# A change to a kernel

A Trainium2 kernel in raw Bass. Each change is traced through the code before it is run; then its result is given, and at the end why.

## The inputs

From the reference program:

~~~python
kernel_name = 'mk_conv_attn_hybrid_d4_conv_nchw384_r4_535f80'
~~~

The reference program's inputs, by name, type and shape:

~~~text
x: float32 [16, 96, 16, 16]
L0_conv_w_qkv: float32 [288, 96]
L0_conv_w_dw: float32 [288, 1, 3, 3]
L0_conv_w_proj: float32 [96, 96]
L0_conv_temperature: float32 [1, 8, 1, 1]
L1_conv_pw_w: float32 [96, 96]
L1_conv_pw_g: float32 [96]
L1_conv_pw_b: float32 [96]
L1_conv_pw_m: float32 [96]
L1_conv_pw_v: float32 [96]
L1_conv_dwk_w: float32 [96, 1, 13, 13]
L1_conv_dwk_g: float32 [96]
L1_conv_dwk_b: float32 [96]
L1_conv_dwk_m: float32 [96]
L1_conv_dwk_v: float32 [96]
L1_conv_dw1_w: float32 [96]
L1_conv_dw1_g: float32 [96]
L1_conv_dw1_b: float32 [96]
L1_conv_dw1_m: float32 [96]
L1_conv_dw1_v: float32 [96]
L2_attn_qkv_w: float32 [288, 96]
L2_attn_proj_w: float32 [96, 96]
L2_attn_proj_b: float32 [96]
L2_attn_temperature: float32 [6, 1, 1]
L2_ffn_gate_w: float32 [96, 4]
L2_ffn_gate_b: float32 [4]
L2_ffn_w1: float32 [4, 96, 384]
L2_ffn_b1: float32 [4, 384]
L2_ffn_w2: float32 [4, 384, 96]
L2_ffn_b2: float32 [4, 96]
L3_attn_w_qkv: float32 [96, 288]
L3_attn_w_proj: float32 [96, 96]
L3_attn_b_proj: float32 [96]
L3_ffn_gate_w: float32 [96, 4]
L3_ffn_gate_b: float32 [4]
L3_ffn_w1: float32 [4, 96, 384]
L3_ffn_b1: float32 [4, 384]
L3_ffn_w2: float32 [4, 384, 96]
L3_ffn_b2: float32 [4, 96]
~~~

## The kernel

This version passes the check below. Parts that the changes do not touch are left out, as marked.

~~~python
from contextlib import ExitStack
import concourse.bass as bass
from concourse import mybir
F32 = mybir.dt.float32
BF16 = mybir.dt.bfloat16
ALU = mybir.AluOpType
ACT = mybir.ActivationFunctionType
AX = mybir.AxisListType
P = 128
B, C, HH, WW = 16, 96, 16, 16
N = HH * WW
T = B * N
NT = T // P
TPI = N // P
PAIRS = B // 2
GN_CH = 3
CA_H, CA_D = 8, 12
H, D = 6, 16
VD = D + 1
E, HID = 4, 384
# ... lines 21 to 44 left out
class Link:
    def __init__(self, eng, sem, base=0):
        self.eng, self.sem, self.base, self.n = eng, sem, base, 0
    def __call__(self, ins):
        self.n += 1
        ins.then_inc(self.sem, 1)
        self.eng.wait_ge(self.sem, self.base + self.n)
# ... lines 52 to 54 left out
    def sb(name, shape, dt=F32):
        return ctx.enter_context(nc.sbuf_tensor(name, shape, dt))
    m = Names()
    m.ps = ctx.enter_context(nc.psum_tensor("ps", [P, 8, 512], F32))
    m.ident = sb("ident", [P, P])
    m.ident_b = sb("ident_b", [P, P], BF16)
# ... lines 61 to 65 left out
    m.headmask = sb("headmask", [C, H])
    m.before = sb("before", [P, 4, E, E])
# ... lines 68 to 70 left out
    m.tok = sb("tok", [P, NT, C])
    m.chan = sb("chan", [C + 1, T])
    m.mv = sb("mv", [P, NT, 2])
# ... lines 74 to 89 left out
        f.gate = sb(f"gate{l}", [C + 1, E])
        f.w1 = sb(f"w1_{l}", [C, E, HID])
# ... lines 92 to 100 left out
    m.s_const, s_pool, s_vecT, s_vecS, s_rstd = (sem(n) for n in ("constants", "pool_own", "vectors_turned", "vectors_kept", "bn_rstd"))
# ... lines 102 to 176 left out
        def _(pe):
            pe.wait_ge(m.s_const, 1)
            pe.wait_ge(s_vec, 16 * n_vec)
            nc.tensor.transpose(m.ps[0:C, 0, 0:NV], m.vecrows[:, :], m.ident[0:NV, 0:NV]).then_inc(s_vecT, 1)
            pe.wait_ge(s_mat, 16 * 7)
            for k, f in enumerate(m.ffn):
                nc.tensor.transpose(m.ps[:, 1, 16 * k:16 * k + E * HC], f.b1rows[:, :],
                                    m.ident[0:E * HC, 0:E * HC]).then_inc(s_vecT, 1)
            pe.wait_ge(s_fold, 2)
            for k in range(NM):
                nc.tensor.transpose(m.ps[0:C + 1, 2 + k // 5, C * (k % 5):C * (k % 5 + 1)], m.raw[:, k, :],
                                    m.ident[0:C, 0:C]).then_inc(s_wps, 1)
# ... lines 189 to 227 left out
def channel_attention(nc, m, sem):
    s_st, s_gm, s_gdve, s_grs, s_xn = (sem(n) for n in ("gn_means", "gn_psum", "gn_dve", "gn_rstd", "gn_done"))
    s_qkv, s_raw, s_ss = (sem(n) for n in ("ca_qkv", "ca_qkv_kept", "ca_squares"))
    s_tap = [sem(f"ca_tap{t}") for t in range(3)]
    s_rn, s_qk, s_tr, s_trs, s_sc, s_nm, s_ex, s_at, s_ap, s_aps, s_out, s_x1, s_pw, s_rc = (sem(n) for n in (
        "ca_norms", "ca_scaled", "ca_turned", "ca_turned_kept", "ca_scores", "ca_max", "ca_exp", "ca_attn",
        "ca_attnproj", "ca_attnproj_kept", "ca_out", "ca_x1", "ca_pool", "ca_recip"))
    ps = m.ps
    with ExitStack() as ctx:
        def sb(name, shape, dt=F32):
            return ctx.enter_context(nc.sbuf_tensor(name, shape, dt))
        st = sb("gn_stats", [C, B, 6])
        mv = sb("gn_mv", [C, B, 2])
        gm = sb("gn_gm", [C, 4, B])
        xn = sb("gn_x", [C, B, N])
# ... lines 243 to 252 left out
        at = sb("ca_at", [C, 2, 2, C])
        apT = sb("ca_apT", [C, 2, C])
        with nc.Block() as block:
            @block.gpsimd
            def _(pool):
                pool.wait_ge(s_gdve, 5)
                pool.tensor_scalar(gm[:, 3, :], gm[:, 3, :], 1e-5, 0.0, ALU.add, ALU.add).then_inc(s_pw, 1)
                pool.wait_ge(s_pw, 1)
                pool.tensor_tensor(gm[:, 1, :], gm[:, 3, :], m.power[0:C, 0:B], ALU.pow).then_inc(s_grs, 1)
                pool.wait_ge(s_ss, 2 * B)
                pool.tensor_scalar(ss[:, :, :], ss[:, :, :], 1e-24, 1e-24, ALU.max, ALU.max).then_inc(s_pw, 1)
                pool.wait_ge(s_pw, 2)
                pool.tensor_tensor(rn[:, :, :].rearrange("p b t -> p (b t)"), ss[:, :, :].rearrange("p b t -> p (b t)"),
                                   m.power[0:C, 0:2 * B], ALU.pow).then_inc(s_pw, 1)
                pool.wait_ge(s_pw, 3)
                pool.tensor_scalar(rn[:, :, 0], rn[:, :, 0], m.vec[:, V_T0:V_T0 + 1], 1.0, ALU.mult, ALU.mult).then_inc(s_rn, 1)
            @block.tensor
            def _(pe):
# ... lines 271 to 305 left out
            def _(act):
# ... lines 307 to 340 left out
            def _(dve):
# ... lines 342 to 364 left out
                with dve.Fori(0, PAIRS) as i:
                    for u in range(2):
                        dve.wait_ge(s_raw, i * 4 + 2 * u + 2)
                        for n, (dy, dx) in enumerate(taps):
                            y0, y1, x0, x1 = max(0, -dy), HH - max(0, dy), max(0, -dx), WW - max(0, dx)
                            k = 3 * (dy + 1) + dx + 1
                            for t in range(3):
# ... lines 372 to 381 left out
                                ins = nc.vector.scalar_tensor_tensor(
# ... lines 383 to 385 left out
                with dve.Fori(0, PAIRS) as i:
# ... lines 387 to 400 left out
                    for u in range(2):
                        dve.wait_ge(s_out, i * 2 + u + 1 + 1)
                        nc.vector.tensor_tensor(m.x1[0:C, bass.ds((2 * i + u) * N, N)], ps[0:C, 6 + u, 0:N],
                                                m.x[:, bass.ds(2 * i + u, 1), :].rearrange("p b n -> p (b n)"), ALU.add).then_inc(s_x1, 1)
                dve.wait_ge(s_x1, B)
def large_conv(nc, m, sem):
    s_win = [sem(f"cv_windows{k}") for k in range(3)]
    s_zero, s_bias, s_pw, s_pwk, s_ct, s_cin = (sem(n) for n in (
        "cv_zeroed", "cv_bias", "cv_pointwise", "cv_pointwise_kept", "cv_turned", "cv_columns"))
    s_cv, s_gl, s_bt, s_btk, s_cm, s_cmk, s_tm, s_tmk, s_st, s_mv = (sem(n) for n in (
        "cv_conv", "cv_gelu", "cv_back", "cv_back_kept", "cv_chan", "cv_chan_kept", "cv_tok", "cv_tok_kept", "cv_stats", "cv_mv"))
    ps = m.ps
    SLOTS = 3
    with ExitStack() as ctx:
        def sb(name, shape, dt=F32):
            return ctx.enter_context(nc.sbuf_tensor(name, shape, dt))
        win = sb("cv_win", [P, SLOTS, CG, WIN])
        rows = sb("cv_rows", [P, 2, C, WW])
# ... lines 419 to 422 left out
        st = sb("cv_st", [P, NT, 6])
        def load_windows(sp, g, k):
            for c in range(CG):
                sp.dma_start(win[WW * c:WW * (c + 1), k, c, :],
                             bass.AP(m.lines_d.tensor, g * (CG * LINE) + c * LINE, [[KW, WW], [1, WIN]])).then_inc(s_win[k], 16)
        with nc.Block() as block:
            @block.sync
            def _(sp):
                for c in range(CG):
                    sp.dma_start(cb[WW * c:WW * (c + 1), :], bass.AP(m.bias_d.tensor, c, [[0, WW], [CG, G]]),
                                 allow_slow_non_contiguous=True).then_inc(s_bias, 16)
                sp.wait_ge(s_zero, 1)
                for k in range(SLOTS):
                    load_windows(sp, k, k)
                with sp.Fori(1, G // SLOTS) as i:
                    for k in range(SLOTS):
                        sp.wait_ge(s_cv, i * SLOTS + (k + 1 - SLOTS))
                        load_windows(sp, i * SLOTS + k, k)
            @block.gpsimd
            def _(pool):
                pool.memset(win[:, :, :, :], 0.0).then_inc(s_zero, 1)
            @block.tensor
            def _(pe):
# ... lines 446 to 450 left out
                for g in range(G):
# ... lines 452 to 455 left out
                    for h in range(2):
                        k = 2 * (g % 2) + h
                        nc.tensor.transpose(ps[:, g // 2 % 4, P * k:P * (k + 1)],
                                            rows[:, h, CG * g:CG * (g + 1), :].rearrange("p c x -> p (c x)"),
                                            m.ident[:, :]).then_inc(s_ct, 1)
                pe.wait_ge(s_cin, G // 2)
                with pe.Fori(0, G // SLOTS) as i:
                    for k in range(SLOTS):
# ... lines 464 to 466 left out
                        for n, j in enumerate(order):
                            y0, y1 = max(0, R - j), HH - max(0, j - R)
                            ins = nc.tensor.matmul(
# ... lines 470 to 473 left out
                        ins.then_inc(s_cv, 1)
                for g in range(G):
# ... lines 476 to 478 left out
                    for h in range(2):
                        k = 2 * h + g % 2
                        nc.tensor.transpose(ps[:, g // 2 % 4, P * k:P * (k + 1)], gl[:, g, h, :], m.ident[:, :]).then_inc(s_bt, 1)
                pe.wait_ge(s_btk, G // 2)
                for h in range(2):
                    for x in range(WW):
                        nc.tensor.transpose(ps[0:C, 4 * h + x // 4, P * (x % 4):P * (x % 4 + 1)], back[:, h, WW - 1 - x, :],
                                            m.ident[:, :]).then_inc(s_cm, 1)
                pe.wait_ge(s_cmk, 8)
                for t in range(NT):
                    nc.tensor.transpose(ps[:, t // 4, C * (t % 4):C * (t % 4 + 1)], m.chan[0:C, P * t:P * (t + 1)],
                                        m.ident[0:C, 0:C]).then_inc(s_tm, 1)
            @block.scalar
            def _(act):
                for s in (s_gl,):
                    act.sem_inc(s, 1)
                nc.scalar.preload_act_table(ACT.Gelu)
                for q in range(0, 8, 2):
                    act.wait_ge(s_pw, 4 * (q + 1))
                    nc.scalar.copy(rows[:, q // 4, :, 4 * (q % 4):4 * (q % 4 + 1)].rearrange("p c x -> p x c"),
                                   ps[:, q, 0:4 * C].rearrange("p (x c) -> p x c", c=C)).then_inc(s_pwk, 1)
                act.wait_ge(s_bias, 16 * CG)
                with act.Fori(0, G // SLOTS) as i:
                    for k in range(SLOTS):
                        act.wait_ge(s_cv, i * SLOTS + k + 1)
                        nc.scalar.activation(gl[:, bass.ds(i * SLOTS + k, 1), :, :].rearrange("p g h n -> p (g h n)"),
                                             ps[:, 4 + k, 0:B * HH], ACT.Gelu,
                                             bias=cb[:, bass.ds(i * SLOTS + k, 1)]).then_inc(s_gl, 1)
                for q in range(0, 8, 2):
                    act.wait_ge(s_cm, 4 * (q + 1))
                    nc.scalar.copy(m.chan[0:C, :].rearrange("c (h n x) -> c h x n", h=2, x=WW)[:, q // 4, 4 * (q % 4):4 * (q % 4 + 1), :],
                                   ps[0:C, q, :].rearrange("p (x n) -> p x n", x=4)).then_inc(s_cmk, 1)
                for q in range(0, 8, 2):
                    act.wait_ge(s_tm, 4 * (q + 1))
                    nc.scalar.copy(m.tok[:, 4 * q:4 * (q + 1), :].rearrange("p t c -> p (t c)"), ps[:, q, 0:4 * C]).then_inc(s_tmk, 1)
            @block.vector
            def _(dve):
# ... lines 516 to 522 left out
                for q in range(G // 2):
                    dve.wait_ge(s_bt, 4 * (q + 1))
                    for h in range(2):
                        ins = nc.vector.tensor_copy(
                            back[:, h, :, 2 * CG * q:2 * CG * (q + 1)].rearrange("p x c -> p c x"),
                            ps[:, q % 4, 2 * P * h:2 * P * (h + 1)].rearrange("p (c x) -> p c x", x=WW))
                    ins.then_inc(s_btk, 1)
                for q in range(1, 8, 2):
                    dve.wait_ge(s_cm, 4 * (q + 1))
                    nc.vector.tensor_copy(m.chan[0:C, :].rearrange("c (h n x) -> c h x n", h=2, x=WW)[:, q // 4, 4 * (q % 4):4 * (q % 4 + 1), :],
                                          ps[0:C, q, :].rearrange("p (x n) -> p x n", x=4)).then_inc(s_cmk, 1)
                for q in range(1, 8, 2):
                    dve.wait_ge(s_tm, 4 * (q + 1))
                    nc.vector.tensor_copy(m.tok[:, 4 * q:4 * (q + 1), :].rearrange("p t c -> p (t c)"), ps[:, q, 0:4 * C]).then_inc(s_tmk, 1)
                dve.wait_ge(s_tmk, 8)
                for t in range(NT):
                    nc.vector.bn_stats(st[:, t, :], m.tok[:, t, :]).then_inc(s_st, 1)
                dve.wait_ge(s_st, NT)
# ... lines 541 to 548 stand in the diff
    link(pool.tensor_tensor(v[:, 1, :], v[:, 0, :], m.power[:, 0:4], ALU.pow))
    pool.wait_ge(*s_free)
    alone(pool, m)
# ... lines 552 to 604 stand in the diff
                for u in range(2):
# ... lines 606 to 760 stand in the diff
        def sb(name, shape, dt=F32):
            return ctx.enter_context(nc.sbuf_tensor(f"ff{layer}_b_{name}", shape, dt))
        xn = sb("xn", [P, 4, C])
        v2 = sb("v2", [P, 2, 4])
        gs = sb("gs", [E, 2, Q])
        sc = sb("sc", [P, NT, E])
        pr = sb("pr", [P, NT, E])
# ... lines 768 to 770 left out
        gate = sb("gate", [P, NT, E])
        bias = sb("bias", [P, 2, 4, C])
        h = sb("h", [P, 2, HC, Q])
        st = sb("st", [P, 4, 6])
        mv = sb("mv", [P, 4, 2])
        fin = sb("fin", [P, 4, C])
        fT = sb("fT", [C, 2, Q])
# ... lines 778 to 793 stand in the diff
                    pool.sem_inc(s_bt, 1)
# ... lines 795 to 802 stand in the diff
                        ins = nc.tensor.transpose(ps[0:C, 0, P * t:P * (t + 1)], xn[:, t, :], m.ident[:, :])
# ... lines 804 to 810 stand in the diff
                    for t in range(4):
                        ins = nc.tensor.transpose(ps[:, 2, E * t:E * (t + 1)], gs[:, 0, P * t:P * (t + 1)], m.ident[0:E, 0:E])
                    ins.then_inc(s_gt, 1)
                def hidden(i, e):
                    for j in range(HC):
                        k = 3 * (e % 2) + j
                        if e >= 2:
# ... lines 818 to 824 stand in the diff
                    if e >= 2:
                        pe.wait_ge(s_ac, i * E + (e - 1) + 1)
                    else:
                        pe.wait_ge(s_ac, i * E + 1)
                    for t in range(4):
                        for j in range(HC):
# ... lines 831 to 842 stand in the diff
                    hidden(i, 2)
                    result(i, 1)
                    hidden(i, 3)
                    result(i, 2)
                    result(i, 3)
                    if last:
                        pe.wait_ge(s_ac, i * E + E + 1)
                        for t in range(4):
                            ins = nc.tensor.transpose(ps[0:C, 0, P * t:P * (t + 1)], fin[:, t, :], m.ident[:, :])
                        ins.then_inc(s_OT, 1)
# ... lines 853 to 868 stand in the diff
                            if j == 0:
                                act.wait_ge(s_Y, i * E + (e - 1) + 1) if e >= 2 else act.wait_ge(s_Y, i * E + 1)
# ... lines 871 to 896 stand in the diff
                own = pr[:, :, :].to_broadcast([P, NT, E, E])
                other = bass.AP(pr[:, :, :].tensor, pr[:, :, :].offset, [pr[:, :, :].ap[0], [E, NT], [0, E], [1, E]])
                before = m.before[:, 0, :, :].rearrange("p a b -> p (a b)")
                link(nc.vector.tensor_tensor(eq[:, :, :, :], other, own, ALU.is_equal))
                link(nc.vector.tensor_tensor(eq[:, :, :, :].rearrange("p t a b -> p t (a b)"), eq[:, :, :, :].rearrange("p t a b -> p t (a b)"),
                                             bass.AP(before.tensor, before.offset, [before.ap[0], [0, NT], [1, E * E]]), ALU.mult))
                link(nc.vector.tensor_tensor(gt[:, :, :, :], other, own, ALU.is_gt))
                link(nc.vector.tensor_tensor(gt[:, :, :, :], gt[:, :, :, :], eq[:, :, :, :], ALU.add))
                link(nc.vector.tensor_reduce(gate[:, :, :], gt[:, :, :, :], AX.X, ALU.add))
                link(nc.vector.scalar_tensor_tensor(gate[:, :, :], gate[:, :, :], 1.5, pr[:, :, :], ALU.is_lt, ALU.mult))
                link(nc.vector.tensor_reduce(one[:, 0, :], gate[:, :, :], AX.X, ALU.add))
                link(nc.vector.tensor_scalar(one[:, 1, :], one[:, 0, :], 1e-9, None, ALU.add))
# ... lines 909 to 940 stand in the diff
        token_attention(nc, m, sem, 2, [m.wT[0:C, M_QKV2 + t, :] for t in range(3)], m.wT[:, M_PROJ2, :])
        experts(nc, m, sem, 2, m.ffn[0])
        token_attention(nc, m, sem, 3, [m.qkv3[:, C * t:C * (t + 1)] for t in range(3)], m.proj3[:, :])
        experts(nc, m, sem, 3, m.ffn[1], out)
def kernel(**inputs):
    import numpy as np
    import concourse.bacc as bacc
# ... lines 948 to 950 left out
    for name in INS:
        arrays[f"in_{name}"] = np.ascontiguousarray(inputs[name])
        a[name] = nc.dram_tensor(f"in_{name}", arrays[f"in_{name}"].shape, F32, kind="ExternalInput").ap()
    out = nc.dram_tensor("out", (B, C, HH, WW), F32, kind="ExternalOutput").ap()
    program(nc, a, out)
    return run_bass_kernel_spmd(nc, [arrays], core_ids=[0]).results[0]["out"]
~~~

## The check

Each version is built for the chip and then run in the instruction-level simulator with its race detector on. The run must end, and the outputs must be finite and agree with the reference within bounds. A version can fail by a data race, a semaphore race, a deadlock, NaN or inf, wrong values, a read of memory that it has not written, or a refusal by the build. The simulator fills memory that was never written with NaN and refuses most reads of bytes that still belong to an earlier tile.

## Change 1, to the kernel above

~~~diff
--- before.py
+++ after.py
@@ -541,8 +541,8 @@
                 for t in range(NT):
                     nc.vector.bn_aggr(m.mv[:, t, :], st[:, t, :]).then_inc(s_mv, 1)
                 dve.wait_ge(s_mv, NT)
-def layer_norm(nc, m, pool, i, xn, v, s_own, s_xn, s_free):
-    link = Link(pool, s_own, i * 3)
+def layer_norm(nc, m, pool, n, i, xn, v, s_own, s_xn, s_free):
+    link = Link(pool, s_own, n * 3)
     mean, var = m.mv[:, bass.ds(4 * i, 4), 0], m.mv[:, bass.ds(4 * i, 4), 1]
     alone(pool, m)
     link(pool.tensor_tensor(v[:, 0, :], var, m.eps[:, :], ALU.add))
@@ -552,53 +552,83 @@
     link(pool.tensor_tensor(xn[:, :, :], m.tok[:, bass.ds(4 * i, 4), :], mean.to_broadcast([P, 4, C]), ALU.subtract))
     alone(pool, m)
     pool.tensor_tensor(xn[:, :, :], xn[:, :, :], v[:, 1, :].to_broadcast([P, 4, C]), ALU.mult).then_inc(s_xn, 1)
-def statistics(nc, m, dve, i, st, mv, s_st, s_mv):
+def statistics(nc, m, dve, n, i, st, mv, s_st, s_mv):
     alone(dve, m)
     for t in range(4):
         nc.vector.bn_stats(st[:, t, :], m.tok[:, bass.ds(4 * i + t, 1), :].rearrange("p t c -> p (t c)")).then_inc(s_st, 1)
-    dve.wait_ge(s_st, i * 8 + 4)
+    dve.wait_ge(s_st, n * 8 + 4)
     alone(dve, m)
     for t in range(4):
         nc.vector.bn_aggr(mv[:, t, :], st[:, t, :]).then_inc(s_st, 1)
-    dve.wait_ge(s_st, i * 8 + 8)
+    dve.wait_ge(s_st, n * 8 + 8)
     nc.vector.tensor_copy(m.mv[:, bass.ds(4 * i, 4), :], mv[:, :, :]).then_inc(s_mv, 1)
 def token_attention(nc, m, sem, layer, w, proj):
-    (s_own, s_xn, s_T, s_xT, s_qk, s_qc, s_v, s_vp, s_S, s_mx, s_M, s_mr, s_ST, s_ex, s_O, s_rc, s_on, s_OT, s_oT, s_pr, s_tk,
-     s_st, s_mv, s_c) = (sem(f"at{layer}_{n}") for n in (
-         "pool_own", "normed", "normed_turned", "xT", "qk", "qk_kept", "v", "v_kept", "scores", "max", "max_turned", "max_rows",
-         "scoresT", "exp", "out", "recip", "out_normed", "out_turned", "outT", "proj", "tok", "stats", "mv", "constants"))
+    (s_own, s_xn, s_T, s_xT, s_qk, s_p1, s_r1, s_p2, s_p3, s_v, s_vp, s_S, s_mx, s_mp, s_M, s_mr, s_ST, s_ex, s_O, s_rc,
+     s_on, s_OT, s_oT, s_pr, s_tk, s_st, s_mv, s_c, s_part, s_stack) = (sem(f"at_{n}") for n in (
+         "pool_own", "normed", "normed_turned", "xT", "qk", "part1", "rest1", "part2", "part3", "v", "v_kept", "scores",
+         "max", "max_parts", "max_turned", "max_rows", "scoresT", "exp", "out", "recip", "out_normed", "out_turned", "outT",
+         "proj", "tok", "stats", "mv", "constants", "parts_stored", "stacks"))
+    s_own_dve = sem("at_dve_own")
     causal = layer == 3
+    first = PAIRS if causal else 0
+    end = first + PAIRS
     mask, maskT = (m.later_b, m.earlier_b) if causal else (m.diag_b, m.diag_b)
     ps = m.ps
-    A, BB = 0, 3
-    CM = C + H
+    MR = 3 * H
+    KR = C + MR
     OW = H * VD
+    W = 2 * N
+    CONSTANTS = 12
     with ExitStack() as ctx:
         def sb(name, shape, dt=F32):
             return ctx.enter_context(nc.sbuf_tensor(f"at{layer}_b_{name}", shape, dt))
         xn = sb("xn", [P, 4, C])
         v2 = sb("v2", [P, 2, 4])
         xT = sb("xT", [C, 2, N])
-        qa = sb("qa", [CM, 2, N])
-        km = sb("km", [CM, 2, H, N])
+        part = sb("part", [C, 3, 2, 2, N], BF16)
+        rest = sb("rest", [C, 2, 2, N])
+        qs = sb("qs", [KR, H, 2, N], BF16)
+        ks = sb("ks", [KR, H, 2, N], BF16)
         vp = sb("vp", [P, 2, TPI, H, OW])
-        mxp = sb("mxp", [P, 2, TPI, CM])
+        mf = sb("mf", [P, 2, 2, TPI, H])
+        mxp = sb("mxp", [P, 2, TPI, KR], BF16)
         pT = sb("pT", [P, 2, TPI, H, N])
         rec = sb("rec", [P, 2, TPI, H])
         on = sb("on", [P, 2, TPI, C])
         oT = sb("oT", [C + 1, 2, N])
         st = sb("st", [P, 4, 6])
         mv = sb("mv", [P, 4, 2])
+        parts_d = nc.dram_tensor(f"at{layer}_parts", [2, H, 3, D, PAIRS, W], BF16, kind="Internal").ap()
         def heads(k):
             return ps[:, k:k + 3, :].rearrange("p k n -> p (k n)").rearrange("p (h n) -> p h n", h=H)
+        def turned_max(u):
+            return ps[0:KR, 6 + u, 0:P].bitcast(BF16)
         with nc.Block() as block:
+            @block.sync
+            def _(sp):
+                def stacks(i):
+                    for k, s in enumerate((s_p1, s_p2, s_p3)):
+                        sp.wait_ge(s, 2 * i + 2)
+                        for t in range(2):
+                            sp.dma_start(parts_d[t, :, 2 - k if t else k, :, bass.ds(i - first, 1), :].rearrange("h d i n -> h d (i n)"),
+                                         part[:, k, t, :, :].rearrange("c u n -> c (u n)")).then_inc(s_part, 16)
+                    sp.wait_ge(s_part, 96 * i + 96)
+                    for row, count in ((0, 3), (3, 2), (5, 1)):
+                        for t, stack in enumerate((qs, ks)):
+                            start = 3 - count if t else 0
+                            sp.dma_start(stack[D * row:D * (row + count), :, :, :].rearrange("r h u n -> r h (u n)"),
+                                         parts_d[t, :, start:start + count, :, bass.ds(i - first, 1), :].rearrange(
+                                             "h k d i n -> (k d) h (i n)")).then_inc(s_stack, 16)
+                stacks(first)
+                with sp.Fori(first + 1, end) as i:
+                    stacks(i)
             @block.gpsimd
             def _(pool):
-                link = Link(pool, s_c)
-                link(pool.memset(km[C:CM, :, :, :], 1.0))
-                for u in range(2):
-                    link(pool.affine_select(out=km[C:CM, u, :, :], in_=km[C:CM, u, :, :], compare_op=ALU.is_equal, fill=0.0,
-                                            base=0, pattern=[[-1, H], [0, N]], channel_multiplier=1))
+                link = Link(pool, s_c, CONSTANTS * causal)
+                link(pool.memset(ks[C:KR, :, :, :], 0.0))
+                for k in range(3):
+                    link(pool.affine_select(out=ks[C:KR, :, :, :], in_=ks[C:KR, :, :, :], compare_op=ALU.not_equal, fill=1.0,
+                                            base=-H * k, pattern=[[-1, H], [0, 2], [0, N]], channel_multiplier=1))
                 link(pool.memset(oT[C:C + 1, :, :], 1.0))
                 link(pool.memset(mxp[:, :, :, :], 0.0))
                 link(pool.memset(vp[:, :, :, :, :], 0.0))
@@ -606,155 +636,226 @@
                     for t in range(TPI):
                         blocks = vp[:, u, t, :, :].rearrange("p h w -> p (h w)")
                         link(pool.memset(bass.AP(blocks.tensor, blocks.offset + D, [blocks.ap[0], [OW + VD, H], [1, 1]]), 1.0))
-                with pool.Fori(0, PAIRS) as i:
-                    layer_norm(nc, m, pool, i, xn, v2, s_own, s_xn, (s_T, i * 2 + 1))
+                pool.sem_inc(s_c, 1)
+                with pool.Fori(first, end) as i:
+                    layer_norm(nc, m, pool, i, i - first, xn, v2, s_own, s_xn, (s_T, i * 2 + 1))
             @block.tensor
             def _(pe):
-                for s in (s_T,):
-                    pe.sem_inc(s, 1)
-                pe.wait_ge(s_c, 10)
-                with pe.Fori(0, PAIRS) as i:
+                if first == 0:
+                    pe.sem_inc(s_T, 1)
+                pe.wait_ge(s_c, CONSTANTS * (1 + causal))
+                def turn(i):
                     pe.wait_ge(s_xn, i + 1)
-                    pe.wait_ge(s_on, i * 2 + 1)
                     for u in range(2):
                         for t in range(TPI):
                             ins = nc.tensor.transpose(ps[0:C, 6 + u, P * t:P * (t + 1)], xn[:, 2 * u + t, :], m.ident[:, :])
                         ins.then_inc(s_T, 1)
-                    pe.wait_ge(s_oT, i * 2 + 1)
-                    pe.wait_ge(s_tk, i * 2 + 1)
-                    for u in range(2):
-                        pe.wait_ge(s_xT, i * 2 + u + 1)
+                def queries_keys(i):
+                    for u in range(2):
+                        pe.wait_ge(s_xT, 2 * i + u + 1)
                         for t in range(2):
                             ins = nc.tensor.matmul(ps[0:C, 3 * u, N * t:N * (t + 1)], w[t], xT[:, u, :], start=True, stop=True)
                         ins.then_inc(s_qk, 1)
+                def values(i):
+                    for u in range(2):
                         for t in range(TPI):
                             ins = nc.tensor.matmul(ps[:, 3 * u + 1, C * t:C * (t + 1)], xT[:, u, P * t:P * (t + 1)], w[2],
                                                    start=True, stop=True)
                         ins.then_inc(s_v, 1)
+                def scores(i):
+                    pe.wait_ge(s_stack, 96 * i + 96)
+                    pe.wait_ge(s_oT, 2 * i + 1)
                     for u in range(2):
                         for t in range(TPI):
                             bank = heads(3 * t)
                             nk = P if causal and t == 0 else N
                             if u == 0:
-                                pe.wait_ge(s_qc, i * 2 + t + 1)
-                                pe.wait_ge(s_vp, i * 2 + t + 1)
+                                pe.wait_ge(s_vp, 2 * i + t + 1)
                             else:
-                                pe.wait_ge(s_qc, i * 2 + 2)
-                                pe.wait_ge(s_mx, i * 4 + t + 1)
+                                pe.wait_ge(s_mx, 4 * i + t + 1)
                             for h in range(H):
-                                nc.tensor.matmul(bank[:, h, 0:nk], qa[0:C, u, P * t:P * (t + 1)], km[0:C, u, h, 0:nk],
+                                nc.tensor.matmul(bank[:, h, 0:nk], qs[0:C, h, u, P * t:P * (t + 1)], ks[0:C, h, u, 0:nk],
                                                  start=True, stop=False)
                                 ins = nc.tensor.matmul(bank[:, h, P * t:P * (t + 1)], m.ident_b[:, :], mask[:, :],
                                                        start=False, stop=True)
                             ins.then_inc(s_S, 1)
-                    for u in range(2):
-                        pe.wait_ge(s_mx, i * 4 + 2 * u + 2)
+                def transposed_scores(i):
+                    for u in range(2):
+                        pe.wait_ge(s_mp, 2 * i + u + 1)
+                        pe.wait_ge(s_tk, 2 * i + u + 1)
                         for t in range(TPI):
-                            ins = nc.tensor.transpose(ps[0:CM, 6 + u, P * t:P * (t + 1)], mxp[:, u, t, :], m.ident[:, :])
+                            ins = nc.tensor.transpose(turned_max(u)[:, P * t:P * (t + 1)], mxp[:, u, t, :], m.ident_b[:, :])
                         ins.then_inc(s_M, 1)
-                        pe.wait_ge(s_mr, i * 2 + u + 1)
+                        pe.wait_ge(s_mr, 2 * i + u + 1)
                         for t in range(TPI):
                             bank = heads(3 * t)
                             n0 = P if causal and t == 1 else 0
                             if u == 0:
-                                pe.wait_ge(s_mx, i * 4 + t + 3)
+                                pe.wait_ge(s_mx, 4 * i + t + 3)
                             else:
-                                pe.wait_ge(s_ex, i * 4 + t + 1)
+                                pe.wait_ge(s_ex, 4 * i + t + 1)
                             for h in range(H):
-                                nc.tensor.matmul(bank[:, h, n0:N], km[:, u, h, P * t:P * (t + 1)], qa[:, u, n0:N],
+                                nc.tensor.matmul(bank[:, h, n0:N], ks[:, h, u, P * t:P * (t + 1)], qs[:, h, u, n0:N],
                                                  start=True, stop=False)
                                 ins = nc.tensor.matmul(bank[:, h, P * t:P * (t + 1)], m.ident_b[:, :], maskT[:, :],
                                                        start=False, stop=True)
                             ins.then_inc(s_ST, 1)
-                    for u in range(2):
-                        pe.wait_ge(s_ex, i * 4 + 2 * u + 2)
+                def weighted_values(i, u):
+                    pe.wait_ge(s_ex, 4 * i + 2 * u + 2)
+                    for t in range(TPI):
+                        terms = [(k, h) for k in range(1 if causal and t == 0 else TPI) for h in range(H)]
+                        for n, (k, h) in enumerate(terms):
+                            ins = nc.tensor.matmul(ps[:, 6 + u, OW * t:OW * (t + 1)], pT[:, u, k, h, P * t:P * (t + 1)],
+                                                   vp[:, u, k, h, :], start=(n == 0), stop=(n == len(terms) - 1))
+                    ins.then_inc(s_O, 1)
+                def project(i):
+                    for u in range(2):
+                        pe.wait_ge(s_on, 2 * i + u + 1)
                         for t in range(TPI):
-                            terms = [(k, h) for k in range(1 if causal and t == 0 else TPI) for h in range(H)]
-                            for n, (k, h) in enumerate(terms):
-                                ins = nc.tensor.matmul(ps[:, 6 + u, OW * t:OW * (t + 1)], pT[:, u, k, h, P * t:P * (t + 1)],
-                                                       vp[:, u, k, h, :], start=(n == 0), stop=(n == len(terms) - 1))
-                        ins.then_inc(s_O, 1)
-                    for u in range(2):
-                        pe.wait_ge(s_on, i * 2 + u + 1 + 1)
-                        pe.wait_ge(s_ex, i * 4 + 3 + u)
+                            ins = nc.tensor.transpose(ps[0:C, 3 * u + 2, P * t:P * (t + 1)], on[:, u, t, :], m.ident[:, :])
+                        ins.then_inc(s_OT, 1)
+                    for u in range(2):
+                        pe.wait_ge(s_oT, 2 * i + u + 2)
                         for t in range(TPI):
-                            ins = nc.tensor.transpose(ps[0:C, 3 * u, P * t:P * (t + 1)], on[:, u, t, :], m.ident[:, :])
-                        ins.then_inc(s_OT, 1)
-                    for u in range(2):
-                        pe.wait_ge(s_oT, i * 2 + u + 1 + 1)
-                        for t in range(TPI):
-                            ins = nc.tensor.matmul(ps[:, 3 * u + 1, C * t:C * (t + 1)], oT[:, u, P * t:P * (t + 1)], proj,
+                            ins = nc.tensor.matmul(ps[:, 6 + u, C * t:C * (t + 1)], oT[:, u, P * t:P * (t + 1)], proj,
                                                    start=True, stop=True)
                         ins.then_inc(s_pr, 1)
+                turn(first)
+                queries_keys(first)
+                values(first)
+                with pe.Fori(first, end - 1) as i:
+                    scores(i)
+                    transposed_scores(i)
+                    turn(i + 1)
+                    pe.wait_ge(s_ex, 4 * i + 4)
+                    queries_keys(i + 1)
+                    weighted_values(i, 0)
+                    weighted_values(i, 1)
+                    values(i + 1)
+                    project(i)
+                scores(end - 1)
+                transposed_scores(end - 1)
+                weighted_values(end - 1, 0)
+                weighted_values(end - 1, 1)
+                project(end - 1)
             @block.scalar
             def _(act):
-                for s in (s_oT,):
-                    act.sem_inc(s, 1)
                 nc.scalar.preload_act_table(ACT.Exp)
-                with act.Fori(0, PAIRS) as i:
-                    for u in range(2):
-                        act.wait_ge(s_T, i * 2 + u + 1 + 1)
-                        nc.scalar.copy(xT[:, u, :], ps[0:C, 6 + u, 0:N]).then_inc(s_xT, 1)
-                    for u in range(2):
-                        act.wait_ge(s_qk, i * 2 + u + 1)
-                        nc.scalar.copy(qa[0:C, u, :], ps[0:C, 3 * u, 0:N])
-                        for h in range(H):
-                            ins = nc.scalar.activation(km[0:C, u, h, :], ps[0:C, 3 * u, N:2 * N], ACT.Copy,
-                                                       scale=m.headmask[:, h:h + 1])
-                        ins.then_inc(s_qc, 1)
-                    for u in range(2):
-                        act.wait_ge(s_M, i * 2 + u + 1)
-                        nc.scalar.copy(qa[C:CM, u, :], ps[C:CM, 6 + u, 0:N]).then_inc(s_mr, 1)
+                if first == 0:
+                    act.sem_inc(s_oT, 1)
+                def parts(i):
+                    for u in range(2):
+                        act.wait_ge(s_qk, 2 * i + u + 1)
+                        nc.scalar.copy(part[:, 0, :, u, :], ps[0:C, 3 * u, :].rearrange("c (t n) -> c t n", t=2)).then_inc(s_p1, 1)
+                    for u in range(2):
+                        act.wait_ge(s_r1, 2 * i + u + 1)
+                        nc.scalar.copy(part[:, 1, :, u, :], rest[:, u, :, :]).then_inc(s_p2, 1)
+                def weights(i):
+                    for u in range(2):
+                        act.wait_ge(s_M, 2 * i + u + 1)
+                        rows = turned_max(u)[C:KR, :]
+                        nc.scalar.copy(qs[C:KR, :, u, :], bass.AP(rows.tensor, rows.offset, [rows.ap[0], [0, H], [1, N]])).then_inc(s_mr, 1)
                         for t in range(TPI):
                             n0 = P if causal and t == 1 else 0
-                            act.wait_ge(s_ST, i * 4 + 2 * u + t + 1)
+                            act.wait_ge(s_ST, 4 * i + 2 * u + t + 1)
                             nc.scalar.activation(pT[:, u, t, :, n0:N], heads(3 * t)[:, :, n0:N], ACT.Exp).then_inc(s_ex, 1)
-                    for u in range(2):
-                        act.wait_ge(s_OT, i * 2 + u + 1)
-                        nc.scalar.copy(oT[0:C, u, :], ps[0:C, 3 * u, 0:N]).then_inc(s_oT, 1)
+                def out(i):
+                    for u in range(2):
+                        act.wait_ge(s_OT, 2 * i + u + 1)
+                        nc.scalar.copy(oT[0:C, u, :], ps[0:C, 3 * u + 2, 0:N]).then_inc(s_oT, 1)
+                parts(first)
+                with act.Fori(first, end - 1) as i:
+                    weights(i)
+                    parts(i + 1)
+                    out(i)
+                weights(end - 1)
+                out(end - 1)
             @block.vector
             def _(dve):
-                for s in (s_on, s_tk):
-                    dve.sem_inc(s, 1)
-                dve.wait_ge(s_c, 10)
-                with dve.Fori(0, PAIRS) as i:
-                    for u in range(2):
-                        dve.wait_ge(s_v, i * 2 + u + 1)
+                if first == 0:
+                    dve.sem_inc(s_tk, 1)
+                dve.wait_ge(s_c, CONSTANTS * (1 + causal))
+                def normed(i):
+                    for u in range(2):
+                        dve.wait_ge(s_T, 2 * i + u + 2)
+                        nc.vector.tensor_copy(xT[:, u, :], ps[0:C, 6 + u, 0:N]).then_inc(s_xT, 1)
+                def parts(i):
+                    for u in range(2):
+                        dve.wait_ge(s_p1, 2 * i + u + 1)
+                        nc.vector.tensor_tensor(rest[:, u, :, :], ps[0:C, 3 * u, :].rearrange("c (t n) -> c t n", t=2),
+                                                part[:, 0, :, u, :], ALU.subtract).then_inc(s_r1, 1)
+                    for u in range(2):
+                        dve.wait_ge(s_p2, 2 * i + u + 1)
+                        nc.vector.tensor_tensor(part[:, 2, :, u, :], rest[:, u, :, :], part[:, 1, :, u, :],
+                                                ALU.subtract).then_inc(s_p3, 1)
+                def values(i):
+                    for u in range(2):
+                        dve.wait_ge(s_v, 2 * i + u + 1)
                         for t in range(TPI):
                             blocks = vp[:, u, t, :, :].rearrange("p h w -> p (h w)")
                             ins = nc.vector.tensor_copy(
                                 bass.AP(blocks.tensor, blocks.offset, [blocks.ap[0], [OW + VD, H], [1, D]]),
                                 ps[:, 3 * u + 1, C * t:C * (t + 1)].rearrange("p (h d) -> p h d", d=D))
                         ins.then_inc(s_vp, 1)
+                def maxima(i):
                     for u in range(2):
                         for t in range(TPI):
                             nk = P if causal and t == 0 else N
-                            dve.wait_ge(s_S, i * 4 + 2 * u + t + 1)
-                            nc.vector.tensor_reduce(mxp[:, u, t, C:CM], heads(3 * t)[:, :, 0:nk], AX.X, ALU.max,
+                            dve.wait_ge(s_S, 4 * i + 2 * u + t + 1)
+                            nc.vector.tensor_reduce(mf[:, u, 0, t, :], heads(3 * t)[:, :, 0:nk], AX.X, ALU.max,
                                                     negate=True).then_inc(s_mx, 1)
-                    for u in range(2):
-                        dve.wait_ge(s_O, i * 2 + u + 1)
-                        o = ps[:, 6 + u, 0:TPI * OW].rearrange("p (t h w) -> p t h w", t=TPI, h=H)
-                        nc.vector.reciprocal(rec[:, u, :, :], o[:, :, :, D]).then_inc(s_rc, 1)
-                        dve.wait_ge(s_rc, i * 2 + u + 1)
-                        nc.vector.tensor_tensor(on[:, u, :, :].rearrange("p t (h d) -> p t h d", d=D), o[:, :, :, 0:D],
-                                                rec[:, u, :, :].to_broadcast([P, TPI, H, D]), ALU.mult).then_inc(s_on, 1)
-                    for u in range(2):
-                        dve.wait_ge(s_pr, i * 2 + u + 1)
-                        tok = m.tok[:, bass.ds(4 * i + 2 * u, 2), :]
-                        nc.vector.tensor_tensor(tok, ps[:, 3 * u + 1, 0:2 * C].rearrange("p (t c) -> p t c", c=C), tok,
+                        own = 6 * i + 3 * u
+                        dve.wait_ge(s_mx, 4 * i + 2 * u + 2)
+                        nc.vector.tensor_copy(mxp[:, u, :, C:C + H], mf[:, u, 0, :, :]).then_inc(s_own_dve, 1)
+                        dve.wait_ge(s_own_dve, own + 1)
+                        nc.vector.tensor_tensor(mf[:, u, 1, :, :], mf[:, u, 0, :, :], mxp[:, u, :, C:C + H],
+                                                ALU.subtract).then_inc(s_own_dve, 1)
+                        dve.wait_ge(s_own_dve, own + 2)
+                        nc.vector.tensor_copy(mxp[:, u, :, C + H:C + 2 * H], mf[:, u, 1, :, :]).then_inc(s_own_dve, 1)
+                        dve.wait_ge(s_own_dve, own + 3)
+                        nc.vector.tensor_tensor(mxp[:, u, :, C + 2 * H:KR], mf[:, u, 1, :, :], mxp[:, u, :, C + H:C + 2 * H],
+                                                ALU.subtract).then_inc(s_mp, 1)
+                def out(i, u):
+                    dve.wait_ge(s_O, 2 * i + u + 1)
+                    o = ps[:, 6 + u, 0:TPI * OW].rearrange("p (t h w) -> p t h w", t=TPI, h=H)
+                    nc.vector.reciprocal(rec[:, u, :, :], o[:, :, :, D]).then_inc(s_rc, 1)
+                    dve.wait_ge(s_rc, 2 * i + u + 1)
+                    nc.vector.tensor_tensor(on[:, u, :, :].rearrange("p t (h d) -> p t h d", d=D), o[:, :, :, 0:D],
+                                            rec[:, u, :, :].to_broadcast([P, TPI, H, D]), ALU.mult).then_inc(s_on, 1)
+                def add(i):
+                    for u in range(2):
+                        dve.wait_ge(s_pr, 2 * i + u + 1)
+                        tok = m.tok[:, bass.ds(4 * (i - first) + 2 * u, 2), :]
+                        nc.vector.tensor_tensor(tok, ps[:, 6 + u, 0:2 * C].rearrange("p (t c) -> p t c", c=C), tok,
                                                 ALU.add).then_inc(s_tk, 1)
-                    dve.wait_ge(s_tk, i * 2 + 2 + 1)
-                    statistics(nc, m, dve, i, st, mv, s_st, s_mv)
-                dve.wait_ge(s_mv, PAIRS)
+                    dve.wait_ge(s_tk, 2 * i + 3)
+                    statistics(nc, m, dve, i, i - first, st, mv, s_st, s_mv)
+                normed(first)
+                parts(first)
+                values(first)
+                with dve.Fori(first, end - 1) as i:
+                    maxima(i)
+                    normed(i + 1)
+                    parts(i + 1)
+                    out(i, 0)
+                    out(i, 1)
+                    values(i + 1)
+                    add(i)
+                maxima(end - 1)
+                out(end - 1, 0)
+                out(end - 1, 1)
+                add(end - 1)
+                dve.wait_ge(s_mv, end)
 def experts(nc, m, sem, layer, f, out=None):
     (s_own, s_xn, s_T, s_xT, s_g, s_gc, s_gt, s_sc, s_nm, s_ex, s_gd, s_bt, s_F, s_h, s_Y, s_ac, s_st, s_mv, s_OT, s_oc, s_bc) = (
-        sem(f"ff{layer}_{n}") for n in (
+        sem(f"ff_{n}") for n in (
             "pool_own", "normed", "normed_turned", "xT", "gate", "gate_kept", "gate_turned", "gate_scores", "gate_shifted",
             "gate_exp", "gate_dve", "biased", "hidden", "gelu", "result", "added", "stats", "mv", "out_turned", "out_kept",
             "pool_bias"))
-    s_store = [sem(f"ff{layer}_stored{k}") for k in range(2)]
+    s_store = [sem(f"ff_stored{k}") for k in range(2)]
     last = out is not None
+    first = PAIRS if last else 0
+    end = first + PAIRS
     ps = m.ps
     Q = 4 * P
     with ExitStack() as ctx:
@@ -778,16 +879,16 @@
         with nc.Block() as block:
             @block.gpsimd
             def _(pool):
-                with pool.Fori(0, PAIRS) as i:
-                    layer_norm(nc, m, pool, i, xn, v2, s_own, s_xn, (s_T, i + 1))
-                pool.wait_ge(s_gd, GATE_STEPS)
-                with pool.Fori(0, PAIRS) as i:
+                with pool.Fori(first, end) as i:
+                    layer_norm(nc, m, pool, i, i - first, xn, v2, s_own, s_xn, (s_T, i + 1))
+                pool.wait_ge(s_gd, GATE_STEPS * (1 + last))
+                with pool.Fori(first, end) as i:
                     link = Link(pool, s_bc, i * (2 * E))
-                    tok = m.tok[:, bass.ds(4 * i, 4), :]
+                    tok = m.tok[:, bass.ds(4 * (i - first), 4), :]
                     for e in range(E):
                         b2 = f.b2[:, e:e + 1, :]
                         alone(pool, m)
-                        link(pool.tensor_tensor(bias[:, e % 2, :, :], gate[:, bass.ds(4 * i, 4), e].to_broadcast([P, 4, C]),
+                        link(pool.tensor_tensor(bias[:, e % 2, :, :], gate[:, bass.ds(4 * (i - first), 4), e].to_broadcast([P, 4, C]),
                                                 bass.AP(b2.tensor, b2.offset, [b2.ap[0], [0, 4], [1, C]]), ALU.mult))
                         alone(pool, m)
                         link(pool.tensor_tensor(tok, tok, bias[:, e % 2, :, :], ALU.add))
@@ -795,8 +896,9 @@
             @block.tensor
             def _(pe):
                 for s in (s_T, s_gt, s_Y, s_OT):
-                    pe.sem_inc(s, 1)
-                with pe.Fori(0, PAIRS) as i:
+                    if first == 0:
+                        pe.sem_inc(s, 1)
+                with pe.Fori(first, end) as i:
                     pe.wait_ge(s_xn, i + 1)
                     pe.wait_ge(s_xT, i + 1)
                     for t in range(4):
@@ -804,7 +906,7 @@
                     ins.then_inc(s_T, 1)
                     pe.wait_ge(s_xT, i + 1 + 1)
                     pe.wait_ge(s_gc, i + 1)
-                    nc.tensor.matmul(ps[0:E, 1, :], f.gate[:, :], m.chan[:, bass.ds(Q * i, Q)], start=True, stop=True).then_inc(s_g, 1)
+                    nc.tensor.matmul(ps[0:E, 1, :], f.gate[:, :], m.chan[:, bass.ds(Q * (i - first), Q)], start=True, stop=True).then_inc(s_g, 1)
                     pe.wait_ge(s_gc, i + 1 + 1)
                     pe.wait_ge(s_sc, i + 1)
                     alone(pe, m)
@@ -818,7 +920,7 @@
                             pe.wait_ge(s_h, i * (E * HC) + ((e - 2) * HC + j + 1) + 1)
                         elif j == 0:
                             pe.wait_ge(s_h, i * (E * HC) + 1)
-                        nc.tensor.matmul(ps[:, k, :], f.w1[:, e, P * j:P * (j + 1)], m.chan[0:C, bass.ds(Q * i, Q)],
+                        nc.tensor.matmul(ps[:, k, :], f.w1[:, e, P * j:P * (j + 1)], m.chan[0:C, bass.ds(Q * (i - first), Q)],
                                          start=True, stop=True).then_inc(s_F, 1)
                 def result(i, e):
                     pe.wait_ge(s_h, i * (E * HC) + (e + 1) * HC + 1)
@@ -831,12 +933,12 @@
                             ins = nc.tensor.matmul(ps[:, 6 + e % 2, C * t:C * (t + 1)], h[:, e % 2, j, P * t:P * (t + 1)],
                                                    f.w2[:, e * HC + j, :], start=(j == 0), stop=(j == HC - 1))
                     ins.then_inc(s_Y, 1)
-                pe.wait_ge(s_xT, PAIRS + 1)
-                pe.wait_ge(s_gc, PAIRS + 1)
-                pe.wait_ge(s_sc, PAIRS + 1)
-                with pe.Fori(0, PAIRS) as i:
+                pe.wait_ge(s_xT, end + 1)
+                pe.wait_ge(s_gc, end + 1)
+                pe.wait_ge(s_sc, end + 1)
+                with pe.Fori(first, end) as i:
                     if last:
-                        pe.wait_ge(s_oc, i + 1)
+                        pe.wait_ge(s_oc, i - first + 1)
                     hidden(i, 0)
                     hidden(i, 1)
                     result(i, 0)
@@ -853,16 +955,17 @@
             @block.scalar
             def _(act):
                 for s in (s_gc, s_h, s_oc):
-                    act.sem_inc(s, 1)
+                    if first == 0:
+                        act.sem_inc(s, 1)
                 nc.scalar.preload_act_table(ACT.Exp)
-                with act.Fori(0, PAIRS) as i:
+                with act.Fori(first, end) as i:
                     act.wait_ge(s_g, i + 1)
                     act.wait_ge(s_gt, i + 1)
                     nc.scalar.copy(gs[:, 0, :], ps[0:E, 1, :]).then_inc(s_gc, 1)
-                act.wait_ge(s_nm, 1)
+                act.wait_ge(s_nm, 1 + last)
                 nc.scalar.activation(pr[:, :, :], sc[:, :, :], ACT.Exp).then_inc(s_ex, 1)
                 nc.scalar.preload_act_table(ACT.Gelu)
-                with act.Fori(0, PAIRS) as i:
+                with act.Fori(first, end) as i:
                     for e in range(E):
                         for j in range(HC):
                             act.wait_ge(s_F, i * (E * HC) + (e * HC + j + 1))
@@ -871,26 +974,27 @@
                             nc.scalar.activation(h[:, e % 2, j, :], ps[:, 3 * (e % 2) + j, :], ACT.Gelu,
                                                  bias=f.b1[:, e * HC + j:e * HC + j + 1]).then_inc(s_h, 1)
                     if last:
-                        act.wait_ge(s_OT, i + 1 + 1)
+                        act.wait_ge(s_OT, i - first + 2)
                         nc.scalar.copy(fT[:, 0, :], ps[0:C, 0, :]).then_inc(s_oc, 1)
-                        act.wait_ge(s_oc, i + 1 + 1)
-                        act.dma_start(out.rearrange("b c h w -> c b (h w)")[:, bass.ds(2 * i, 2), :],
+                        act.wait_ge(s_oc, i - first + 2)
+                        act.dma_start(out.rearrange("b c h w -> c b (h w)")[:, bass.ds(2 * (i - first), 2), :],
                                       fT[:, 0, :].rearrange("c (b n) -> c b n", n=N)).then_inc(s_store[0], 16)
-                        act.wait_ge(s_store[0], i * 16 + 16)
+                        act.wait_ge(s_store[0], (i - first) * 16 + 16)
             @block.vector
             def _(dve):
                 for s in (s_xT, s_sc, s_ac):
-                    dve.sem_inc(s, 1)
-                with dve.Fori(0, PAIRS) as i:
+                    if first == 0:
+                        dve.sem_inc(s, 1)
+                with dve.Fori(first, end) as i:
                     dve.wait_ge(s_T, i + 1 + 1)
-                    nc.vector.tensor_copy(m.chan[0:C, bass.ds(Q * i, Q)], ps[0:C, 0, :]).then_inc(s_xT, 1)
+                    nc.vector.tensor_copy(m.chan[0:C, bass.ds(Q * (i - first), Q)], ps[0:C, 0, :]).then_inc(s_xT, 1)
                     dve.wait_ge(s_gt, i + 1 + 1)
-                    nc.vector.tensor_copy(sc[:, bass.ds(4 * i, 4), :], ps[:, 2, 0:4 * E].rearrange("p (t e) -> p t e", e=E)).then_inc(s_sc, 1)
-                dve.wait_ge(s_sc, PAIRS + 1)
-                link = Link(dve, s_gd)
+                    nc.vector.tensor_copy(sc[:, bass.ds(4 * (i - first), 4), :], ps[:, 2, 0:4 * E].rearrange("p (t e) -> p t e", e=E)).then_inc(s_sc, 1)
+                dve.wait_ge(s_sc, end + 1)
+                link = Link(dve, s_gd, GATE_STEPS * last)
                 link(nc.vector.tensor_reduce(one[:, 0, :], sc[:, :, :], AX.X, ALU.max))
                 nc.vector.tensor_tensor(sc[:, :, :], sc[:, :, :], one[:, 0, :].to_broadcast([P, NT, E]), ALU.subtract).then_inc(s_nm, 1)
-                dve.wait_ge(s_ex, 1)
+                dve.wait_ge(s_ex, 1 + last)
                 link(nc.vector.tensor_reduce(one[:, 1, :], pr[:, :, :], AX.X, ALU.add))
                 link(nc.vector.reciprocal(one[:, 2, :], one[:, 1, :]))
                 link(nc.vector.tensor_tensor(pr[:, :, :], pr[:, :, :], one[:, 2, :].to_broadcast([P, NT, E]), ALU.mult))
@@ -909,32 +1013,35 @@
                 link(nc.vector.reciprocal(one[:, 2, :], one[:, 1, :]))
                 link(nc.vector.tensor_tensor(gate[:, :, :], gate[:, :, :], one[:, 2, :].to_broadcast([P, NT, E]), ALU.mult))
                 assert link.n == GATE_STEPS
-                with dve.Fori(0, PAIRS) as i:
+                with dve.Fori(first, end) as i:
                     dve.wait_ge(s_bt, i + 1)
                     if last:
-                        dve.wait_ge(s_OT, i + 1)
+                        dve.wait_ge(s_OT, i - first + 1)
                     for e in range(E):
                         dve.wait_ge(s_Y, i * E + (e + 1) + 1)
                         if e:
                             dve.wait_ge(s_ac, i * E + e + 1)
                         for t in range(4):
-                            tok = m.tok[:, bass.ds(4 * i + t, 1), :].rearrange("p t c -> p (t c)")
+                            tok = m.tok[:, bass.ds(4 * (i - first) + t, 1), :].rearrange("p t c -> p (t c)")
                             dst = fin[:, t, :] if last and e == E - 1 else tok
                             ins = nc.vector.scalar_tensor_tensor(
                                 dst, ps[:, 6 + e % 2, C * t:C * (t + 1)],
-                                gate[:, bass.ds(4 * i + t, 1), e], tok, ALU.mult, ALU.add)
+                                gate[:, bass.ds(4 * (i - first) + t, 1), e], tok, ALU.mult, ALU.add)
                         ins.then_inc(s_ac, 1)
                     if not last:
                         dve.wait_ge(s_ac, i * E + E + 1)
-                        statistics(nc, m, dve, i, st, mv, s_st, s_mv)
+                        statistics(nc, m, dve, i, i - first, st, mv, s_st, s_mv)
                 if not last:
-                    dve.wait_ge(s_mv, PAIRS)
+                    dve.wait_ge(s_mv, end)
 GATE_STEPS = 14
 def program(nc, a, out):
     with ExitStack() as ctx:
         m = buffers(nc, ctx)
+        made = {}
         def sem(name):
-            return ctx.enter_context(nc.semaphore(name))
+            if name not in made:
+                made[name] = ctx.enter_context(nc.semaphore(name))
+            return made[name]
         setup(nc, m, a, sem)
         channel_attention(nc, m, sem)
         large_conv(nc, m, sem)
~~~

### Trace

1. Hunks in order.
 - `layer_norm` and `statistics` gain `n`, the semaphore index, beside `i`, the data index.
 - `token_attention` names its semaphores without the layer and adds `s_p1`, `s_r1`, `s_p2`, `s_p3`, `s_mp`, `s_part`, `s_stack`, `s_own_dve`. Layer 3 counts from `first = 8` to `end = 16`. `qa`/`km` become `part`, `rest`, `qs`, `ks`, `mf`, and `parts_d` is a DRAM scratch with DMAs on sync. The PE, ACT and DVE bodies are regrouped into a software pipeline. PSUM banks 0–5 hold scores, 6–7 hold turned tokens, maxima, weighted values and, newly, projections.
 - `experts` gets the same `first`/`end` offsets with shared `ff_` semaphores.
 - `program` caches semaphores in `made`.

2. Constants. Pool's links on `s_c` are one memset of `ks`, three selects, memsets of `oT`, `mxp` and `vp`, then four in the `u`, `t` loops. That is 11, and `pool.sem_inc(s_c, 1)` makes 12 = `CONSTANTS`. Layer 3's base is 12 and its consumers wait for 24. The select leaves 1.0 where p − 6k − h = 0, so rows 96 to 113 of `ks` hold three head indicators. The counts agree.

3. Carried counts for layer normalisation. Is `s_T` right at i = 0 and i = 8? PE adds one at the start and two per `turn`. Pool waits 2i+1: 1 at i = 0, and 17 at i = 8, which is 1 + 16. `s_own` takes three links per trip with base 3n, so 24 at n = 8. `statistics` takes eight increments per trip and waits 8n+4 and 8n+8. These close by arithmetic.

4. Splitting into parts, i = 0. ACT waits `s_qk` and copies `part[:, 0]`. DVE waits `s_p1` and subtracts into `rest`. ACT waits `s_r1` and copies `part[:, 1]`. DVE waits `s_p2` and writes `part[:, 2]`, raising `s_p3`. Sync waits each of the three at 2, issues six stores (96 on `s_part`), waits 96, then issues six loads (96 on `s_stack`). PE waits 96 before `scores(0)`. The full multiple is awaited, which the Trainium skill on DMA demands before dependent reads. At i = 1 the waits are 4 and 192, consistent.

5. Are `qs` and `ks` overwritten by `stacks(1)` while PE still reads them? Those loads need `s_p1 >= 4`, hence `queries_keys(1)`, which PE issues after `transposed_scores(0)`. Matmuls complete in program order by the Trainium skill's TensorE page, so the reads have ended. `part[:, 0]` is rewritten by ACT only after `weights(0)`, which follows `s_M`, hence `scores(0)`, hence `s_stack` for trip 0, which followed the stores.

6. Scores on banks 0–5 at i = 0. For u = 0, t = 0 the group takes banks 0–2. Bank 0 held queries and keys, whose last reader is DVE's `rest` subtraction, behind `s_stack`. Bank 1 held values, read before `s_vp` reaches 1. For t = 1, bank 4 is released at `s_vp` 2. For u = 1, `s_mx` at 1 and 2 releases each group. `pe.wait_ge(s_oT, 2 * i + 1)` meets ACT's initial one. Order holds.

7. DVE's `maxima(0)`: `s_mx` rises to 2, the copy into `mxp` raises `s_own_dve` to 1, the subtraction to 2, the next copy to 3, and the last subtraction raises `s_mp` to 1. For u = 1, `own` is 3, and it ends with `s_own_dve` at 6 and `s_mp` at 2. Each read after write has its wait.

8. `transposed_scores(0)`, u = 0. `pe.wait_ge(s_mp, 1)` is met. `pe.wait_ge(s_tk, 2 * i + u + 1)` asks 1, and `dve.sem_inc(s_tk, 1)` supplies it. The transposes into bank 6 and the scores for u = 0 follow, ACT raising `s_mr` to 1 and `s_ex` to 2.

9. The same step, u = 1. `s_mp >= 2` is met. The `s_tk` wait now asks 0 + 1 + 1 = 2. Who can raise `s_tk` from 1 to 2? The only other increment is in `add`: `ALU.add).then_inc(s_tk, 1)`, behind `dve.wait_ge(s_pr, 2 * i + u + 1)`. At i = 0, u = 0 that needs `s_pr >= 1`.

10. Who raises `s_pr`? Only `project(0)` on PE, whose place in the loop body comes after `transposed_scores(i)`, `turn(i + 1)`, `queries_keys(i + 1)`, both `weighted_values` and `values(i + 1)`. PE stands at the `s_tk` wait inside `transposed_scores(0)` and cannot reach it.

11. Might the initial value be larger? The end of `add` waits `2 * i + 3`, which for i = 0 is 1 + 2, so the start value is one by that line too. `made` shares `at_tok` only between layers 2 and 3, and `large_conv` uses `cv_tok` and `cv_tok_kept`. Layer 2 runs first, so nothing carries in. The removed code waited `s_tk` at `i * 2 + 1` once, with no `u`.

12. The other engines at that moment. ACT in `weights(0)`, u = 1, waits `s_M >= 2`, which PE has not issued. DVE after `maxima(0)` is in `normed(1)`, waiting `s_T >= 4`, which needs `turn(1)`. Sync in `stacks(1)` waits `s_p1`. Pool has written `xn` for pair 1 and waits for `s_T >= 5` for pair 2. Every engine waits on PE, and PE waits on DVE.

13. Remaining places. `project` waits `s_on` at 2i+u+1 with no starting one, and the starting one for `s_on` was removed with it, so they match. `s_oT` at 2i+u+2 counts the starting one. In `experts`, `s_OT` and `s_oc` move only in the last layer and are used with `i - first`. `s_gd` waits 14 and then 28. `s_nm` and `s_ex` use `1 + last`. These offsets agree.

14. Build rules. `turned_max` is 128 fp32 columns read as 256 bf16, and the transpose takes bf16 in and out with even unit-step runs, as the PSUM page requires. The store DMA pairs a 6×16×512 view with a 96×512 one. Element counts match, and whether the builder accepts unequal shapes is not shown by the printed lines. SBUF trades about 14 KiB of `qa`/`km` for about 22 KiB per partition of parts and stacks, and no total can be formed.

15. Weighing. The stop in steps 9 to 12 is met on every schedule, in the first trip of layer 2, before any later access matters. No unordered access was found before it. A build refusal over DMA shapes is the only competitor, and it is merely possible. The forecast is that the run hangs with PE waiting for `s_tk` to reach 2.

Verdict before the run: it deadlocks (chance of passing: 4 in 100).

### Result

The version deadlocked.

~~~text
DeadlockException: Deadlock detected!
simulate(): machine quiescent with 11 timeline(s) still parked — deadlock:
  Core 0: PE waits for DVE, DVE waits for PE.
  The program has branches, so an instruction said to be still to come may never run.
  Core 0: PE is stuck at I-2039 (Matmult, kernel.py:687): at_tok (Sem185) is 1 and must be >= 2. DVE I-2539 (TensorTensor, kernel.py:829) would add 1, but comes 19 instructions after I-2503, where DVE is stuck; 7 more instructions would add to it.
  Core 0: DVE is stuck at I-2503 (TensorCopy, kernel.py:781): at_normed_turned (Sem163) is 3 and must be >= 4. PE I-2072 (Matmult, kernel.py:651) would add 1, but comes 29 instructions after I-2039, where PE is stuck; 5 more instructions would add to it.
  Core 0: PL is stuck at I-1889 (EventSemaphore, just before kernel.py:552): at_normed_turned (Sem163) is 3 and must be >= 5. PE I-2072 (Matmult, kernel.py:651) would add 1, but comes 29 instructions after I-2039, where PE is stuck; 5 more instructions would add to it.
  Core 0: SP is stuck at I-4980 (FusedRegOps, just before kernel.py:613): at_part1 (Sem166) is 2 and m
~~~

## Trying a fix

Steps 9 and 10 found it: PE at I-2039 needs `at_tok` 2 but has 1, and DVE I-2539 lies behind PE's own projection. Banks 6 and 7 need only pair i-1's additions, which bring the count to `2 * i + 1`, so the wait must drop `u`.

~~~diff
--- before.py
+++ after.py
@@ -683,5 +683,5 @@
                     for u in range(2):
                         pe.wait_ge(s_mp, 2 * i + u + 1)
-                        pe.wait_ge(s_tk, 2 * i + u + 1)
+                        pe.wait_ge(s_tk, 2 * i + 1)
                         for t in range(TPI):
                             ins = nc.tensor.transpose(turned_max(u)[:, P * t:P * (t + 1)], mxp[:, u, t, :], m.ident_b[:, :])
~~~

At i = 0 the starting count satisfies both waits; at i = 8 it is 17, the count layer 2 leaves. DVE finishes `add(i - 1)` before `maxima(i)`, so no new cycle arises and both banks are free. The risk is a fault that the stop hid: a race in the pipelined part, or wrong values from the three-part stacks. The counts and row pairings traced by hand close, so a pass is likely. Chance of passing: 84 in 100.

The patched version passed the check.

The run confirms that the build, the whole run and the output bounds hold with `2 * i + 1`; the patched version was not run on a chip. The patch cures the fault and gives up no overlap: `add(i - 1)` comes before `maxima(i)` on DVE, so the `s_mp` wait above already implies the count. The second trip through the `u` loop repeats the same threshold. No other printed place needs mending.

## Why change 1 failed

The deciding rule comes from the code: an engine's stream cannot pass a wait whose threshold can be reached only through an increment that depends on later instructions of that stream. Before the change, the wait was `i * 2 + 1`, once per trip and without `u`, so the starting one met it on the first trip. A chip's engines, synchronised through semaphores alone, would hang too; not run there.

The trace in hindsight. Steps 9 and 10 decided it, and step 12's picture of DVE, Pool and sync agrees with the printed part of the message, which is cut off before any line for ACT.

Step 13 is false in "`s_OT` and `s_oc` move only in the last layer": layer 2's `if first == 0` also raises each by 1, and the last layer's waits count that starting one.

Step 14's doubt about unequal DMA shapes and the unformed space total is settled: the failing version was built and simulated, and the patched version, which passed, keeps both.

To carry over. When a wait stands ahead of its producer's work in a loop body, run the first trip for each inner index, and check that the start value plus the increments possible by then reach the threshold.
